# A change to a kernel

A Trainium2 kernel in raw Bass. Each change is traced through the code before it is run; then its result is given, and at the end why.

## The inputs

From the reference program:

~~~python
kernel_name = 'mk_adj_preln_d2_adj_r2_d3e357'
~~~

The reference program's inputs, by name, type and shape:

~~~text
x: float32 [128, 64, 256]
adj: int32 [128, 64, 64]
L0_gnn_attn_w: float32 [3, 512]
L0_gnn_attn_b: float32 [3]
L0_gnn_W1: float32 [3, 256, 1024]
L0_gnn_b1: float32 [3, 1024]
L0_gnn_W2: float32 [3, 1024, 256]
L0_gnn_b2: float32 [3, 256]
L0_gnn_g1: float32 [3, 256]
L0_gnn_beta1: float32 [3, 256]
L0_gnn_g2: float32 [3, 256]
L0_gnn_beta2: float32 [3, 256]
L1_gnn_weights: float32 [2, 256, 256]
L1_gnn_bias: float32 [16, 256]
~~~

## The kernel

This version passes the check below. Parts that the changes do not touch are left out, as marked.

~~~python
from contextlib import ExitStack
import concourse.bass as bass
from concourse import mybir
F32 = mybir.dt.float32
F16 = mybir.dt.float16
I32 = mybir.dt.int32
ALU = mybir.AluOpType
ACT = mybir.ActivationFunctionType
AX_X = mybir.AxisListType.X
P = 128
N = 64
D = 256
K = D // P
F = 4 * D
C = F // P
L = 3
LABELS = 16
R = 4
# ... lines 19 to 21 left out
RING = 4
# ... lines 23 to 25 left out
SA = 16.0
SP = 256.0
SW = 64.0
SL = 16.0
FFN_LAG = 3
class Unit:
    def __init__(self, B, j, units):
        self.B, self.j, self.units = B, j, units
        self.fixed = isinstance(B, int)
        self.p = j // TEAM % L
    def there(self):
        return not self.fixed or 0 <= self.B * TURN + self.j < self.units
    def group(self):
        return self.B * TEAM + (self.j // TURN * TEAM + self.j % TEAM)
    def turns_of_two(self):
        return self.B * (TEAM // 2) + ((self.j // TURN * TEAM + self.j % TEAM) // 2 + 1)
    def ends(self):
        return self.p == L - 1 and self.there()
    def starts(self):
        return self.p == 0 and self.there()
    def done(self, each, n=0):
        if not self.fixed:
            return self.B * (TURN * each) + (self.j * each + n)
        k = self.B * TURN + self.j
        return min(max(k, 0), self.units) * each + (n if self.there() else 0)
def gnn_block(nc, x, adj, adjt_g, attn_w, attn_b, w1, b1, w2, b2, g1, g1_row, beta1, beta1_row, g2, beta2, wl, lab, out):
# ... lines 52 to 56 left out
    with ctx:
        def sb(name, shape, dt=F32):
            return ctx.enter_context(nc.sbuf_tensor(name, shape, dt))
        def psum(name, shape, dt=F32):
            return ctx.enter_context(nc.psum_tensor(name, shape, dt))
        def sem(name):
            return ctx.enter_context(nc.semaphore(name))
        w1_hi = sb("w1_hi", [P, L, K, F], F16)
        w1_lo = sb("w1_lo", [P, L, K, F], F16)
        w2_hi = sb("w2_hi", [P, L, C, D], F16)
        w2_lo = sb("w2_lo", [P, L, C, D], F16)
        wl_hi = sb("wl_hi", [P, K, D], F16)
# ... lines 69 to 75 stand in the diff
        c1_r = sb("c1_r", [P, L, D])
        b2_r = sb("b2_r", [P, L, D])
        g2_r = sb("g2_r", [P, L, D])
        beta2_r = sb("beta2_r", [P, L, D])
        attn_r = sb("attn_r", [P, L, 2, D])
        attn_b_r = sb("attn_b_r", [P, L])
        g1_c = sb("g1_c", [P, L, K])
        g1_s = sb("g1_s", [P, L, K])
        beta1_c = sb("beta1_c", [P, L, K])
        b1_c = sb("b1_c", [P, L, C])
        b1_f = sb("b1_f", [P, L, C])
        ident = sb("ident", [P, P], F16)
        blocks = sb("blocks", [P, P])
        delta = sb("delta", [P, N])
        wl_eye = sb("wl_eye", [P, K, D])
        labels = sb("labels", [P, LABELS // 2])
# ... lines 92 to 98 stand in the diff
        off = [sb(f"off{i}", [P, R, N]) for i in range(TEAM)]
        xs = [sb(f"xs{i}", [P, R, D]) for i in range(3)]
        x_hi = sb("x_hi", [P, R, D], F16)
# ... lines 102 to 104 left out
        diag = sb("diag", [P, R, N])
        score = sb("score", [P, R, N])
        leaky = sb("leaky", [P, R, N])
        row_max = sb("row_max", [P, R])
        shifted = sb("shifted", [P, R, N])
        expd = sb("expd", [P, R, N])
        row_sum = sb("row_sum", [P, R])
        row_sum_s = sb("row_sum_s", [P, R])
        inv_sum = sb("inv_sum", [P, 2, R])
        p_hi = sb("p_hi", [P, R, P], F16)
        p_lo = sb("p_lo", [P, R, P], F16)
# ... lines 116 to 126 left out
        xn = y
# ... lines 128 to 133 left out
        shift = sb("shift", [P, 4, R])
        x2 = [sb(f"x2_{i}", [P, R, D]) for i in range(2)]
        r_hi = sb("r_hi", [P, R, D], F16)
# ... lines 137 to 146 stand in the diff
        ps_s = psum("ps_s", [P, K, ROWS], F16)
# ... lines 148 to 155 stand in the diff
        adj_loaded = sem("adj_loaded")
        x_again_loaded = sem("x_again_loaded")
        adjt_loaded = sem("adjt_loaded")
        stored = sem("stored")
        masks = sem("masks")
        halves_set = sem("halves_set")
        c1_ready = sem("c1_ready")
        rows_scaled = sem("rows_scaled")
        g1s_ready = sem("g1s_ready")
        w1_hi_ready = sem("w1_hi_ready")
        w1_lo_ready = sem("w1_lo_ready")
        w2_hi_ready = sem("w2_hi_ready")
        w2_lo_ready = sem("w2_lo_ready")
        b1_summed = sem("b1_summed")
        b1_ready = sem("b1_ready")
# ... lines 171 to 178 left out
        in_ready = sem("in_ready")
# ... lines 180 to 188 left out
        exp_ready = sem("exp_ready")
        sum_ready = sem("sum_ready")
        sum_scaled = sem("sum_scaled")
        inv_ready = sem("inv_ready")
        p_hi_ready = sem("p_hi_ready")
        p_lo_ready = sem("p_lo_ready")
        p_turned = sem("p_turned")
# ... lines 196 to 221 left out
        xn_ready = sem("xn_ready")
        xg_ready = sem("xg_ready")
        x_ready = sem("x_ready")
        x_again_ready = sem("x_again_ready")
# ... lines 226 to 229 left out
        last_norm = sem("last_norm")
        r_hi_ready = sem("r_hi_ready")
        r_lo_ready = sem("r_lo_ready")
        r_turned = sem("r_turned")
        rt_ready = sem("rt_ready")
        adjt_h_ready = sem("adjt_h_ready")
        onehot_ready = sem("onehot_ready")
        counted = sem("counted")
        counts_ready = sem("counts_ready")
# ... lines 239 to 248 stand in the diff
            with eng.Fori(1, G // TEAM - 1) as B:
                for j in range(TURN):
                    body(B, j)
# ... lines 252 to 255 left out
        block = ctx.enter_context(nc.Block())
        def wait(eng, semaphore, value):
            if not isinstance(value, int) or value > 0:
# ... lines 259 to 275 stand in the diff
                sp.wait_ge(w2_lo_ready, L)
                sp.dma_start(stage2[:, 0:2 * K, :], wl).then_inc(stage2_in, 16)
                sp.dma_start(lab_f[:, :], lab).then_inc(lab_in, 16)
            def body(B, j):
                coming, e, v, a3 = (Unit(B, j + i, U) for i in (4, 3, -1, -3))
                if j == -BEFORE:
                    sp.dma_start(x_in[e.j % 2][:, :, :], x_g[0]).then_inc(x_loaded[e.j % 2], 16)
                if coming.starts():
                    n = coming.group()
                    wait(sp, in_ready, (n - 1) * R)
                    sp.dma_start(x_in[coming.j % 2][:, :, :], x_g[n]).then_inc(x_loaded[coming.j % 2], 16)
                if e.starts():
# ... lines 288 to 302 stand in the diff
                        sp.dma_start(adjt_in[s * N:(s + 1) * N, :], adjt_g[n]).then_inc(adjt_loaded, 16)
                if a3.ends():
                    g = a3.group()
                    sp.wait_ge(result_ready, g * 2 + 2)
                    sp.dma_start(out_g[g], result[:, :, :]).then_inc(stored, 16)
            program(sp, body)
            sp.wait_ge(stored, 16 * G)
        @block.gpsimd
        def _(pool):
# ... lines 312 to 320 left out
            nc.gpsimd.memset(p_hi[:, :, :], 0.0)
            nc.gpsimd.memset(p_lo[:, :, :], 0.0).then_inc(masks, 1)
            pool.wait_ge(masks, 1)
            mark(delta[:, :], [[-1, N]], 0).then_inc(masks, 1)
            pool.wait_ge(masks, 2)
            mark(delta[:, :], [[-1, N]], -N).then_inc(masks, 1)
# ... lines 327 to 339 stand in the diff
                nc.gpsimd.tensor_tensor(shift[:, ln, :], neg_mean[:, ln, :], rstd[:, ln, :], ALU.mult).then_inc(done, 1)
            def body(B, j):
                a2, v, now, w, e = (Unit(B, j + i, U) for i in (-2, -1, 0, 1, 3))
                if e.starts():
                    n = e.group()
                    pool.wait_ge(in_var, n * 2 + 2)
                    wait(pool, in_ready, n * R)
                    scale_and_shift(LN_IN, in_rstd, n * 2 + 1)
                if w.there():
# ... lines 349 to 354 stand in the diff
                    nc.gpsimd.tensor_tensor(x_again[:, :, :], x_again[:, :, :], rows_of(beta2_r, L - 1), ALU.add).then_inc(x_again_ready, 1)
                if w.there():
                    pool.wait_ge(u_var, w.done(2, 2))
# ... lines 358 to 360 left out
                    nc.gpsimd.tensor_tensor(hb[w.j % 2][:, :, :], h[:, :, :], rows_of(g1_r, w.p), ALU.mult).then_inc(hg_ready, 1)
                if v.there():
                    pool.wait_ge(y_var, v.done(2, 2))
                    scale_and_shift(LN_Y, y_rstd, v.done(2, 1))
                if w.there():
                    pool.wait_ge(hg_ready, w.done(1, 1))
                    nc.gpsimd.tensor_tensor(hb[w.j % 2][:, :, :], hb[w.j % 2][:, :, :], rows_of(c1_r, w.p), ALU.add).then_inc(hb_ready, 1)
                if a2.ends():
                    g = a2.group()
# ... lines 370 to 396 stand in the diff
                act.wait_ge(wl_steps, 2)
                nc.scalar.activation(wl_hi[:, :, :], wl_eye[:, :, :], ACT.Copy, scale=SL).then_inc(wl_hi_ready, 1)
                act.wait_ge(lab_in, 16)
# ... lines 400 to 409 stand in the diff
                            act.wait_ge(b1_ready, now.p + 1)
                        act.wait_ge(hidden, now.done(C, c + 1))
                        wait(act, act_lo_ready, now.done(C, c + 1 - RING))
                        nc.scalar.activation(act32[:, c % RING, :], ps_h[c % 2][:, :], ACT.Gelu, bias=b1_f[:, now.p, c:c + 1],
                                             scale=1.0 / (SA * SW)).then_inc(act_ready, 1)
                        act.wait_ge(act_ready, now.done(C, c + 1))
                        wait(act, second, now.done(2 * C, 2 * (c + 1 - RING)))
                        nc.scalar.activation(act_hi[:, c % RING, :], act32[:, c % RING, :], ACT.Copy, scale=SA).then_inc(act_hi_ready, 1)
                    if c == 0 and a3.ends():
                        g = a3.group()
                        act.wait_ge(counted, g + 1)
                        nc.scalar.activation(counts[:, :], ps_counts, ACT.Copy, scale=SL).then_inc(counts_ready, 1)
                    if c == 0 and w.there():
                        act.wait_ge(p_turned, w.done(1, 1))
                        wait(act, mixed, w.done(2))
                        nc.scalar.activation(pt[:, :, :, :].rearrange("p s r i -> p (s r i)"), ps_t[:, :],
                                             ACT.Copy).then_inc(pt_ready, 1)
                    if c == 1 and a3.ends():
                        g = a3.group()
                        act.wait_ge(r_turned, g * 2 + 1)
                        nc.scalar.activation(rt[:, 0, :, :], ps_s[:, :, :], ACT.Copy).then_inc(rt_ready, 1)
# ... lines 431 to 441 stand in the diff
                        act.wait_ge(u_rstd, w.done(2, 2))
                        for r in range(R):
                            nc.scalar.activation(h[:, r, :], u[:, r, :], ACT.Identity, bias=shift[:, LN_U, r:r + 1],
                                                 scale=rstd[:, LN_U, r:r + 1]).then_inc(h_ready, 1)
                    if c == 4 and s.there():
                        act.wait_ge(shift_ready, s.done(1, 1))
                        wait(act, p_lo_ready, s.done(2))
                        nc.scalar.activation(expd[:, :, :], shifted[:, :, :], ACT.Exp).then_inc(exp_ready, 1)
                    if c == 5 and v.there():
# ... lines 451 to 460 left out
                    if c in (1, 2) and e.starts():
                        n = e.group()
                        act.wait_ge(in_rstd, n * 2 + 2)
                        wait(act, u_ready, upto(now, R))
                        for r in HALVES[c - 1]:
                            nc.scalar.activation(xs[j % 3][:, r, :], x_in[e.j % 2][:, r, :], ACT.Relu, bias=shift[:, LN_IN, r:r + 1],
                                                 scale=rstd[:, LN_IN, r:r + 1]).then_inc(in_ready, 1)
                    if c == 7 and a2.ends():
                        g = a2.group()
                        act.wait_ge(last_rstd, g * 2 + 2)
                        wait(act, r_lo_ready, g)
# ... lines 472 to 477 stand in the diff
            dve.wait_ge(masks, 1)
            for s in range(2):
                rows = slice(s * N, (s + 1) * N)
                nc.vector.memset(blocks[rows, rows], 1.0)
                for l in range(LABELS // 2):
                    label = l + s * (LABELS // 2)
# ... lines 484 to 499 stand in the diff
                for s in range(2):
                    wait(dve, wl_steps, s)
                    nc.vector.tensor_tensor(wl_eye[:, :, :], wl_eye[:, :, :], both[:, :, s, :], ALU.add).then_inc(wl_steps, 1)
                dve.wait_ge(wl_hi_ready, 2)
                nc.vector.scalar_tensor_tensor(out=wl_lo[:, :, :], in0=wl_eye[:, :, :], scalar=SL, in1=wl_hi[:, :, :],
                                               op0=ALU.mult, op1=ALU.subtract).then_inc(wl_ready, 1)
                nc.vector.scalar_tensor_tensor(out=lab_lo[:, :], in0=lab_f[:, :], scalar=SL, in1=lab_hi[:, :],
                                               op0=ALU.mult, op1=ALU.subtract).then_inc(wl_ready, 1)
# ... lines 508 to 510 left out
            def aggregate(ln, mv_done, mv_value, var_done, eps=EPS, scale=1.0):
                for r in range(R):
                    nc.vector.bn_aggr(mv[:, ln, r, :], stats[:, ln, r, :]).then_inc(mv_done, 1)
                dve.wait_ge(mv_done, mv_value)
                nc.vector.tensor_scalar(var[:, ln, :], mv[:, ln, :, 1], eps, scale, ALU.add, ALU.mult).then_inc(var_done, 1)
# ... lines 516 to 539 stand in the diff
                                nc.vector.tensor_tensor_reduce(dots_junk[:, i, :], xs[s.j % 3][:, r, :], attn_r[:, s.p, i, :], 1.0 / SA,
                                                               attn_b_r[:, s.p:s.p + 1] if i == 0 else 0.0, ALU.mult, ALU.add,
                                                               s_ij[:, s.j % 2, i, r:r + 1]).then_inc(dots_ready, 1)
                    if c == 1 and s.there():
                        dve.wait_ge(dots_ready, s.done(2 * R, 2 * R))
# ... lines 545 to 557 stand in the diff
                        dve.wait_ge(inv_ready, w.done(1, 1))
                        for r in range(R):
                            if r % 2 == 0:
                                dve.wait_ge(mixed, w.done(2, r // 2 + 1))
                            nc.vector.scalar_tensor_tensor(out=u[:, r, :], in0=ps_a[r // 2][:, r % 2, :],
                                                           scalar=inv_sum[:, w.j % 2, r:r + 1], in1=xs[w.j % 3][:, r, :],
                                                           op0=ALU.mult, op1=ALU.add).then_inc(u_ready, 1)
                        dve.wait_ge(u_ready, w.done(R, R))
                        statistics(LN_U, u, u_stats)
# ... lines 567 to 573 stand in the diff
                                                           in1=hb[v.j % 2][:, 2 * i:2 * i + 2, :], op0=ALU.mult,
                                                           op1=ALU.add).then_inc(y_ready, 1)
                    if c == 3 and s.there():
                        dve.wait_ge(spread, s.done(1, 1))
                        dve.wait_ge(off_ready, s.group() + 1)
                        for r in range(R):
                            nc.vector.scalar_tensor_tensor(out=score[:, r, :], in0=ps_s32[:, r * N:(r + 1) * N],
                                                           scalar=s_ij[:, s.j % 2, 0, r:r + 1], in1=off[s.j % TEAM][:, r, :],
                                                           op0=ALU.add, op1=ALU.add).then_inc(scored, 1)
# ... lines 583 to 593 left out
                    if c == 4 and w.there():
                        dve.wait_ge(h_ready, w.done(R, R))
                        wait(dve, h_turned, w.done(2))
                        nc.vector.tensor_scalar(h_hi[:, :, :], h[:, :, :], SA, None, ALU.mult).then_inc(h_hi_ready, 1)
                        dve.wait_ge(h_hi_ready, w.done(1, 1))
                        nc.vector.scalar_tensor_tensor(out=h_lo[:, :, :], in0=h[:, :, :], scalar=SA, in1=h_hi[:, :, :],
                                                       op0=ALU.mult, op1=ALU.subtract).then_inc(h_lo_ready, 1)
                    if c == 5 and e.starts():
                        n = e.group()
                        dve.wait_ge(adj_loaded, n * 16 + 16)
                        nc.vector.tensor_tensor(adj_f[:, :, :], adj_in[:, :, :], delta[:, :].unsqueeze(1).to_broadcast([P, R, N]),
                                                ALU.add).then_inc(adj_f_ready, 1)
                        dve.wait_ge(adj_f_ready, n + 1)
# ... lines 607 to 613 stand in the diff
                        wait(dve, stored, g * 16)
                        i = c - 5
                        dve.wait_ge(mapped, g * 2 + i + 1)
# ... lines 617 to 649 stand in the diff
                        n = coming.group()
                        dve.wait_ge(x_loaded[coming.j % 2], coming.turns_of_two() * 16)
                        wait(dve, in_rstd, n * 2)
# ... lines 653 to 657 left out
                    if last_step:
                        dve.wait_ge(last_stats, a2.group() * R + R)
                    if entry_step:
                        dve.wait_ge(in_stats, coming.group() * R + R)
                    of, chunk = (v, C - 1) if c == 0 else (now, c - 1)
                    if of.there():
                        dve.wait_ge(act_hi_ready, of.done(C, chunk + 1))
                        nc.vector.scalar_tensor_tensor(out=act_lo[:, chunk % RING, :], in0=act32[:, chunk % RING, :], scalar=SA,
                                                       in1=act_hi[:, chunk % RING, :], op0=ALU.mult,
                                                       op1=ALU.subtract).then_inc(act_lo_ready, 1)
                    if tail_step:
                        aggregate(LN_Y, y_mv, v.done(R, R), y_var)
                    if mix_step:
                        aggregate(LN_U, u_mv, w.done(R, R), u_var, eps=EPS * SA ** 2)
                    if last_step:
# ... lines 673 to 688 stand in the diff
                for k in range(K):
                    for n, (a, b) in enumerate(((w1_hi, 0), (w1_hi, 1), (w1_lo, 0))):
                        mm = nc.tensor.matmul(ps_h[c % 2][:, :], a[:, v.p, k, c * P:(c + 1) * P], ht[v.j % 2][:, b, k, :],
                                              start=(k == 0 and n == 0), stop=(k == K - 1 and n == 2))
                mm.then_inc(hidden, 1)
            def second_product(v, c):
                pe.wait_ge(act_lo_ready, v.done(C, c + 1))
                for r in range(R):
                    if c == 0 and r % 2 == 0:
                        wait(pe, y_ready, v.done(2, r // 2 - 1))
                    for n, (a, b) in enumerate(((act_hi, w2_hi), (act_hi, w2_lo), (act_lo, w2_hi))):
                        mm = nc.tensor.matmul(ps_f[r // 2][:, r % 2, :], a[:, c % RING, r * P:(r + 1) * P], b[:, v.p, c, :],
                                              start=(c == 0 and r % 2 == 0 and n == 0), stop=(c == C - 1 and n == 2),
                                              skip_group_check=True)
                    if r % 2:
                        mm.then_inc(second, 1)
            def turn(to_hi, hi, to_lo, lo, done):
                for to, of in ((to_hi, hi), (to_lo, lo)):
                    for r in range(R):
                        for k in range(K):
                            mm = nc.tensor.transpose(to[:, k, r * P:(r + 1) * P], of[:, r, k * P:(k + 1) * P], ident[:, :])
                    mm.then_inc(done, 1)
            ps_t_k = ps_t[:, :].rearrange("p (k r) -> p k r", k=K)
            pe.wait_ge(masks, MASK_STEPS)
# ... lines 713 to 727 stand in the diff
                    if c == 0 and w.there():
                        pe.wait_ge(p_lo_ready, w.done(2, 2))
                        wait(pe, ht_ready, upto(now, 2))
                        for i, of in enumerate((p_hi, p_lo)):
                            for r in range(R):
                                mm = nc.tensor.transpose(ps_t[:, (i * R + r) * P:(i * R + r + 1) * P], of[:, r, :], ident[:, :])
                        mm.then_inc(p_turned, 1)
                    if c == 1 and a3.ends():
                        g = a3.group()
                        pe.wait_ge(r_lo_ready, g + 1)
                        wait(pe, ht_ready, upto(now, 2))
                        wait(pe, pt_ready, upto(w, 1))
                        turn(ps_s, r_hi, ps_t_k, r_lo, r_turned)
                    if c == 1 and w.there():
# ... lines 742 to 749 left out
                        for r in range(R):
                            for n, (a, b) in enumerate(((0, x_hi), (0, x_lo), (1, x_hi))):
                                mm = nc.tensor.matmul(ps_a[r // 2][:, r % 2, :], pt[:, a, r, :], b[:, r, :],
# ... lines 753 to 762 left out
                    if c in (3, 4) and a3.ends():
# ... lines 764 to 768 left out
                        for r in HALVES[c - 3]:
                            tile = slice(r * P, (r + 1) * P)
                            for n, (a, b) in enumerate(((0, wl_hi), (0, wl_lo), (1, wl_hi))):
                                for k in range(K):
# ... lines 773 to 775 left out
                            mm = nc.tensor.matmul(ps_a[r // 2][:, r % 2, :], counts[:, tile], lab_lo[:, :], start=False, stop=True)
                            if r % 2:
                                mm.then_inc(mapped, 1)
                    if c == 6 and w.there():
                        pe.wait_ge(h_lo_ready, w.done(1, 1))
                        wait(pe, scored, upto(s, R))
                        wait(pe, pt_ready, upto(w, 1))
# ... lines 783 to 788 stand in the diff
                            pe.wait_ge(result_ready, g * 2 - 1)
                        pe.wait_ge(onehot_ready, g * 2 + 2)
                        wait(pe, u_ready, upto(w, R))
                        for l in range(LABELS // 2):
                            mm = nc.tensor.matmul(ps_counts, pick[:, l, :], onehot[:, l, :],
                                                  start=(l == 0), stop=(l == LABELS // 2 - 1))
                        mm.then_inc(counted, 1)
                    if c < FFN_LAG and v.there():
                        second_product(v, c + C - FFN_LAG)
                    if c >= FFN_LAG and now.there():
                        second_product(now, c - FFN_LAG)
            program(pe, body)
def kernel(x, adj, L0_gnn_attn_w, L0_gnn_attn_b, L0_gnn_W1, L0_gnn_b1, L0_gnn_W2, L0_gnn_b2, L0_gnn_g1, L0_gnn_beta1,
# ... lines 802 to 810 left out
    def row(a):
# ... lines 812 to 838 left out
~~~

## The check

Each version is built for the chip and then run in the instruction-level simulator with its race detector on. The run must end, and the outputs must be finite and agree with the reference within bounds. A version can fail by a data race, a semaphore race, a deadlock, NaN or inf, wrong values, a read of memory that it has not written, or a refusal by the build. The simulator fills memory that was never written with NaN and refuses most reads of bytes that still belong to an earlier tile. The race detector takes semaphore waits and drains, with what follows from them, as order. Queue order serves between TensorE's matmuls and transposes, except in the row-tile case below; on another engine it does not order a compute instruction's write after an earlier compute instruction's read, whatever the distance. It also counts as data races, when nothing orders them, two engines on one PSUM bank and 32-partition quadrant, reads included; two matmuls from different row tiles of one tiling mode into one bank and quadrant; and two Pool instructions in which different Q7 cores both read or both write the same 16 partitions, the cores being counted from each operand's start partition. A wait on an engine's compute instruction covers its earlier compute instructions. Most reads of SBUF or PSUM bytes last written under another tensor's name are refused, padding included.

## Change 1, to the kernel above

~~~diff
--- before.py
+++ after.py
@@ -69,7 +69,7 @@
         wl_lo = sb("wl_lo", [P, K, D], F16)
         lab_hi = sb("lab_hi", [LABELS, D], F16)
         lab_lo = sb("lab_lo", [LABELS, D], F16)
-        stage1 = sb("stage1", [P, K, F])
+        stage1 = [sb(f"stage1_{i}", [P, K, F]) for i in range(2)]
         stage2 = sb("stage2", [P, C, D])
         lab_f = sb("lab_f", [LABELS, D])
         g1_r = sb("g1_r", [P, L, D])
@@ -92,7 +92,6 @@
         pick = sb("pick", [P, LABELS // 2, LABELS], F16)
         half = sb("half", [P, R])
         x_in = [sb(f"x_in{i}", [P, R, D]) for i in range(2)]
-        x_again = sb("x_again", [P, R, D])
         adj_in = sb("adj_in", [P, R, N], I32)
         adjt_in = sb("adjt_in", [P, ROWS], I32)
         adj_f = sb("adj_f", [P, R, N])
@@ -137,10 +136,11 @@
         r_lo = sb("r_lo", [P, R, D], F16)
         rt = sb("rt", [P, 2, K, ROWS], F16)
         adjt_h = sb("adjt_h", [P, ROWS], F16)
+        x_again = stage1[1][:, 0, :].rearrange("p (r d) -> p r d", r=R)
         onehot = stage2[:, :, :].bitcast(F16).rearrange("p l (s d) -> p (l s d)", s=2).rearrange("p (l r) -> p l r", r=ROWS)
         counts = sb("counts", [LABELS, ROWS], F16)
-        last_n = stage1[:, 0, :].rearrange("p (r d) -> p r d", r=R)
-        result = stage1[:, 1, :].rearrange("p (r d) -> p r d", r=R)
+        last_n = stage1[0][:, 0, :].rearrange("p (r d) -> p r d", r=R)
+        result = stage1[0][:, 1, :].rearrange("p (r d) -> p r d", r=R)
         ps_h = [psum(f"ps_h{i}", [P, ROWS]) for i in range(2)]
         ps_f = [psum(f"ps_f{i}", [P, 2, D]) for i in range(2)]
         ps_a = [psum(f"ps_a{i}", [P, 2, D]) for i in range(2)]
@@ -148,8 +148,10 @@
         ps_t = psum("ps_t", [P, 2 * ROWS], F16)
         ps_s32 = ps_s[:, :, :].rearrange("p k r -> p (k r)").bitcast(F32)
         ps_counts = ps_a[0][0:LABELS, :, :].rearrange("p s d -> p (s d)")
-        consts_in = sem("consts_in")
-        stage1_in = sem("stage1_in")
+        columns_in = sem("columns_in")
+        attn_in = sem("attn_in")
+        rows_in = sem("rows_in")
+        stage1_in = [sem(f"stage1_in{i}") for i in range(2)]
         stage2_in = sem("stage2_in")
         lab_in = sem("lab_in")
         x_loaded = [sem(f"x_loaded{i}") for i in range(2)]
@@ -239,10 +241,10 @@
         mapped = sem("mapped")
         result_ready = sem("result_ready")
         MASK_STEPS = 6
-        CONSTS = 10
         HALVES = (range(0, R // 2), range(R // 2, R))
         U = G * L
         BEFORE, AFTER = 3, 3
+        W1_SLOTS, W2_SLOTS, LAST_MAP_SLOT = {0: 1, 2: 2}, {1: 1, 3: 2}, 5
         def program(eng, body):
             for j in range(-BEFORE, TURN):
                 body(0, j)
@@ -259,17 +261,21 @@
                 eng.wait_ge(semaphore, value)
         @block.sync
         def _(sp):
-            def load_constants():
+            def load_columns():
                 for tile, row in ((g1_c, g1), (beta1_c, beta1), (b1_c, b1)):
-                    sp.dma_start(tile[:, :, :], row).then_inc(consts_in, 16)
-                sp.dma_start(attn_r[:, :, :, :].rearrange("p l s d -> p (l s d)"), attn_w.to_broadcast([P, L * 2 * D])).then_inc(consts_in, 16)
-                sp.dma_start(attn_b_r[:, :], attn_b.to_broadcast([P, L])).then_inc(consts_in, 16)
+                    sp.dma_start(tile[:, :, :], row).then_inc(columns_in, 16)
+            def load_attention():
+                sp.dma_start(attn_r[:, :, :, :].rearrange("p l s d -> p (l s d)"), attn_w.to_broadcast([P, L * 2 * D])).then_inc(attn_in, 16)
+                sp.dma_start(attn_b_r[:, :], attn_b.to_broadcast([P, L])).then_inc(attn_in, 16)
+            def load_rows():
                 for tile, row in ((g1_r, g1_row), (c1_r, beta1_row), (b2_r, b2), (g2_r, g2), (beta2_r, beta2)):
-                    sp.dma_start(tile[:, :, :].rearrange("p l d -> p (l d)"), row.to_broadcast([P, L * D])).then_inc(consts_in, 16)
-            def load_layer(l):
-                wait(sp, w1_lo_ready, K * l)
-                wait(sp, b1_summed, l)
-                sp.dma_start(stage1[:, :, :], w1[l].rearrange("(k p) f -> p k f", p=P)).then_inc(stage1_in, 16)
+                    sp.dma_start(tile[:, :, :].rearrange("p l d -> p (l d)"), row.to_broadcast([P, L * D])).then_inc(rows_in, 16)
+            def load_w1(l):
+                if l >= 2:
+                    sp.wait_ge(w1_lo_ready, K * (l - 1))
+                    sp.wait_ge(b1_summed, l - 1)
+                sp.dma_start(stage1[l % 2][:, :, :], w1[l].rearrange("(k p) f -> p k f", p=P)).then_inc(stage1_in[l % 2], 16)
+            def load_w2(l):
                 wait(sp, w2_lo_ready, l)
                 sp.dma_start(stage2[:, :, :], w2[l].rearrange("(c p) d -> p c d", p=P)).then_inc(stage2_in, 16)
             def load_last_map():
@@ -288,15 +294,22 @@
                     n = e.group()
                     wait(sp, adj_f_ready, n)
                     sp.dma_start(adj_in[:, :, :], adj_g[n]).then_inc(adj_loaded, 16)
-                if j == -BEFORE:
-                    load_constants()
-                if j < 0:
-                    load_layer(j + BEFORE)
-                if e.fixed and B == 0 and j == 0:
+                if j == -3:
+                    load_columns()
+                    load_attention()
+                    load_w1(0)
+                    load_w2(0)
+                    load_w1(1)
+                    load_rows()
+                if j == -2:
+                    load_w1(2)
+                if e.fixed and B == 0 and j in W2_SLOTS:
+                    load_w2(W2_SLOTS[j])
+                if e.fixed and B == 0 and j == LAST_MAP_SLOT:
                     load_last_map()
                 if v.ends():
                     n = v.group()
-                    wait(sp, x_ready, Unit(B, j - 2, U).done(1, 1))
+                    wait(sp, x_ready, Unit(B, j - 2, U).done(2, 2))
                     sp.dma_start(x_again[:, :, :], x_g[n]).then_inc(x_again_loaded, 16)
                     wait(sp, adjt_h_ready, n)
                     for s in range(2):
@@ -327,13 +340,9 @@
             mark(ident[:, :], [[-1, P]], 0).then_inc(masks, 1)
             mark(wl_eye[:, 0, :], [[-1, D]], 0).then_inc(masks, 1)
             mark(wl_eye[:, 1, :], [[-1, D]], P).then_inc(masks, 1)
-            pool.wait_ge(consts_in, 16 * CONSTS)
-            nc.gpsimd.tensor_tensor(c1_r[:, :, :], c1_r[:, :, :], b2_r[:, :, :], ALU.add).then_inc(c1_ready, 1)
-            pool.wait_ge(c1_ready, 1)
-            pool.wait_ge(rows_scaled, 2)
             pool.wait_ge(masks, MASK_STEPS)
-            def rows_of(tile, l):
-                return tile[:, l, :].unsqueeze(1).to_broadcast([P, R, D])
+            def rows_of(tile, l, tiles=R):
+                return tile[:, l, :].unsqueeze(1).to_broadcast([P, tiles, D])
             def scale_and_shift(ln, done, value):
                 nc.gpsimd.tensor_tensor(rstd[:, ln, :], var[:, ln, :], half[:, :], ALU.pow).then_inc(done, 1)
                 pool.wait_ge(done, value)
@@ -349,6 +358,11 @@
                     pool.wait_ge(x_hi_ready, w.done(1, 1))
                     wait(pool, mixed, w.done(2))
                     nc.gpsimd.tensor_tensor(x_lo[:, :, :], xs[w.j % 3][:, :, :], x_hi[:, :, :], ALU.subtract).then_inc(x_lo_ready, 1)
+                if j == -1:
+                    pool.wait_ge(rows_in, 16 * 5)
+                    nc.gpsimd.tensor_tensor(c1_r[:, :, :], c1_r[:, :, :], b2_r[:, :, :], ALU.add).then_inc(c1_ready, 1)
+                    pool.wait_ge(c1_ready, 1)
+                    pool.wait_ge(rows_scaled, 2)
                 if v.ends():
                     g = v.group()
                     pool.wait_ge(x_again_loaded, g * 16 + 16)
@@ -370,27 +384,30 @@
                     pool.wait_ge(last_var, g * 2 + 2)
                     scale_and_shift(LN_LAST, last_rstd, g * 2 + 1)
                 if v.there():
-                    pool.wait_ge(xn_ready, v.done(R, R))
                     if v.p < L - 1:
                         to, rest = xs[j % 3], rows_of(beta2_r, v.p)
                         wait(pool, u_ready, upto(now, R))
                     else:
                         to, rest = x2[v.j % 2], x_again[:, :, :]
                         wait(pool, result_ready, (v.group() - 1) * 2)
-                    nc.gpsimd.tensor_tensor(to[:, :, :], xn[:, :, :], rows_of(g2_r, v.p), ALU.mult).then_inc(xg_ready, 1)
-                    pool.wait_ge(xg_ready, v.done(1, 1))
-                    if v.p == L - 1:
-                        pool.wait_ge(x_again_ready, v.group() + 1)
-                    nc.gpsimd.tensor_tensor(to[:, :, :], to[:, :, :], rest, ALU.add).then_inc(x_ready, 1)
+                    for i in range(2):
+                        half_rows = slice(2 * i, 2 * i + 2)
+                        pool.wait_ge(xn_ready, v.done(R, R // 2 * (i + 1)))
+                        nc.gpsimd.tensor_tensor(to[:, half_rows, :], xn[:, half_rows, :], rows_of(g2_r, v.p, 2), ALU.mult).then_inc(xg_ready, 1)
+                        pool.wait_ge(xg_ready, v.done(2, i + 1))
+                        if v.p == L - 1 and i == 0:
+                            pool.wait_ge(x_again_ready, v.group() + 1)
+                        nc.gpsimd.tensor_tensor(to[:, half_rows, :], to[:, half_rows, :], rest[:, half_rows, :], ALU.add).then_inc(x_ready, 1)
             program(pool, body)
         @block.scalar
         def _(act):
-            def prepare(l):
+            def prepare_w1(l):
                 act.wait_ge(g1s_ready, 1)
-                act.wait_ge(stage1_in, 16 * (l + 1))
+                act.wait_ge(stage1_in[l % 2], 16 * (l // 2 + 1))
                 for k in range(K):
-                    nc.scalar.activation(w1_hi[:, l, k, :], stage1[:, k, :], ACT.Copy,
+                    nc.scalar.activation(w1_hi[:, l, k, :], stage1[l % 2][:, k, :], ACT.Copy,
                                          scale=g1_s[:, l, k:k + 1]).then_inc(w1_hi_ready, 1)
+            def prepare_w2(l):
                 act.wait_ge(stage2_in, 16 * (l + 1))
                 nc.scalar.activation(w2_hi[:, l, :, :], stage2[:, :, :], ACT.Copy, scale=SW).then_inc(w2_hi_ready, 1)
             def prepare_last():
@@ -400,10 +417,6 @@
                 nc.scalar.activation(lab_hi[:, :], lab_f[:, :], ACT.Copy, scale=SL).then_inc(wl_hi_ready, 1)
             def body(B, j):
                 a3, a2, v, now, w, s, e = (Unit(B, j + i, U) for i in (-3, -2, -1, 0, 1, 2, 3))
-                if j < 0:
-                    prepare(j + BEFORE)
-                if now.fixed and B == 0 and j == 1:
-                    prepare_last()
                 for c in range(C):
                     if now.there():
                         if now.fixed and c == 0:
@@ -431,11 +444,11 @@
                         act.wait_ge(r_turned, g * 2 + 2)
                         nc.scalar.activation(rt[:, 1, :, :].rearrange("p k r -> p (k r)"), ps_t[:, :],
                                              ACT.Copy).then_inc(rt_ready, 1)
-                    if c == 2 and s.there():
+                    if c == 1 and s.there():
                         if s.p == 0:
                             act.wait_ge(in_ready, s.group() * R + R)
                         else:
-                            act.wait_ge(x_ready, a2.done(1, 1))
+                            act.wait_ge(x_ready, a2.done(2, 2))
                         wait(act, mixed, s.done(2))
                         nc.scalar.activation(x_hi[:, :, :], xs[s.j % 3][:, :, :], ACT.Copy).then_inc(x_hi_ready, 1)
                     if c == 3 and w.there():
@@ -472,6 +485,19 @@
                         for r in range(R):
                             nc.scalar.activation(last_n[:, r, :], x2[a2.j % 2][:, r, :], ACT.Relu, bias=shift[:, LN_LAST, r:r + 1],
                                                  scale=rstd[:, LN_LAST, r:r + 1]).then_inc(last_norm, 1)
+                        act.wait_ge(last_norm, g * R + R)
+                        wait(act, r_turned, g * 2)
+                        nc.scalar.activation(r_hi[:, :, :], last_n[:, :, :], ACT.Copy).then_inc(r_hi_ready, 1)
+                    if c == 3 and j == -BEFORE:
+                        prepare_w1(0)
+                        prepare_w2(0)
+                    if c == 7 and now.fixed and B == 0:
+                        if j in W1_SLOTS:
+                            prepare_w1(W1_SLOTS[j])
+                        if j in W2_SLOTS:
+                            prepare_w2(W2_SLOTS[j])
+                        if j == LAST_MAP_SLOT:
+                            prepare_last()
             program(act, body)
         @block.vector
         def _(dve):
@@ -484,16 +510,20 @@
                     nc.vector.memset(labels[rows, l:l + 1], float(label))
                     set_last = nc.vector.memset(pick[rows, l, label:label + 1], 1.0)
             set_last.then_inc(halves_set, 1)
-            def prepare(l):
+            dve.wait_ge(masks, MASK_STEPS)
+            dve.wait_ge(halves_set, 1)
+            def prepare_w1(l):
                 for k in range(K):
                     dve.wait_ge(w1_hi_ready, K * l + k + 1)
-                    nc.vector.scalar_tensor_tensor(out=w1_lo[:, l, k, :], in0=stage1[:, k, :], scalar=g1_s[:, l, k:k + 1],
+                    nc.vector.scalar_tensor_tensor(out=w1_lo[:, l, k, :], in0=stage1[l % 2][:, k, :], scalar=g1_s[:, l, k:k + 1],
                                                    in1=w1_hi[:, l, k, :], op0=ALU.mult, op1=ALU.subtract).then_inc(w1_lo_ready, 1)
-                dve.wait_ge(b1_summed, l + 1)
-                nc.vector.tensor_tensor(b1_f[:, l, :], ps_f[0][:, 0, 0:C], b1_c[:, l, :], ALU.add).then_inc(b1_ready, 1)
+            def prepare_w2(l):
                 dve.wait_ge(w2_hi_ready, l + 1)
                 nc.vector.scalar_tensor_tensor(out=w2_lo[:, l, :, :], in0=stage2[:, :, :], scalar=SW, in1=w2_hi[:, l, :, :],
                                                op0=ALU.mult, op1=ALU.subtract).then_inc(w2_lo_ready, 1)
+            def prepare_b1(l):
+                dve.wait_ge(b1_summed, l + 1)
+                nc.vector.tensor_tensor(b1_f[:, l, :], ps_f[0][:, 0, l * C:(l + 1) * C], b1_c[:, l, :], ALU.add).then_inc(b1_ready, 1)
             def prepare_last():
                 dve.wait_ge(stage2_in, 16 * (L + 1))
                 both = stage2[:, 0:2 * K, :].rearrange("p (k s) o -> p k s o", s=2)
@@ -516,24 +546,46 @@
                 nc.vector.tensor_scalar(neg_mean[:, ln, :], mv[:, ln, :, 0], -1.0, None, ALU.mult).then_inc(var_done, 1)
             def body(B, j):
                 a3, a2, v, now, w, s, e = (Unit(B, j + i, U) for i in (-3, -2, -1, 0, 1, 2, 3))
-                if j < 0:
-                    if j == -BEFORE:
-                        dve.wait_ge(halves_set, 1)
-                        dve.wait_ge(masks, MASK_STEPS)
-                        dve.wait_ge(consts_in, 16 * CONSTS)
-                        nc.vector.tensor_scalar(g1_s[:, :, :], g1_c[:, :, :], SW, None, ALU.mult).then_inc(g1s_ready, 1)
-                        dve.wait_ge(g1s_ready, 1)
-                        for row in (g2_r, beta2_r):
-                            nc.vector.tensor_scalar(row[:, 0:L - 1, :], row[:, 0:L - 1, :], SA, None, ALU.mult).then_inc(rows_scaled, 1)
-                    prepare(j + BEFORE)
-                if now.fixed and B == 0 and j == 1:
-                    prepare_last()
                 for c in range(C):
+                    if c == 0 and a3.ends():
+                        g = a3.group()
+                        wait(dve, r_turned, g * 2)
+                        dve.wait_ge(r_hi_ready, g + 1)
+                        nc.vector.tensor_tensor(r_lo[:, :, :], last_n[:, :, :], r_hi[:, :, :], ALU.subtract).then_inc(r_lo_ready, 1)
+                    if c in (0, 4) and a2.ends():
+                        g = a2.group()
+                        if c == 0:
+                            dve.wait_ge(adjt_loaded, g * 32 + 32)
+                            nc.vector.tensor_copy(adjt_h[:, :], adjt_in[:, :]).then_inc(adjt_h_ready, 1)
+                            dve.wait_ge(adjt_h_ready, g + 1)
+                            wait(dve, counted, g)
+                        for l in range(LABELS // 4) if c == 0 else range(LABELS // 4, LABELS // 2):
+                            one = nc.vector.tensor_scalar(onehot[:, l, :], adjt_h[:, :], labels[:, l:l + 1], None, ALU.is_equal)
+                        one.then_inc(onehot_ready, 1)
+                    if c == 6 and s.there():
+                        dve.wait_ge(exp_ready, s.done(1, 1))
+                        wait(dve, p_turned, s.done(1))
+                        nc.vector.tensor_reduce(row_sum[:, :], expd[:, :, :], AX_X, ALU.add).then_inc(sum_ready, 1)
+                        for i in range(2):
+                            rows = slice(i * N, (i + 1) * N)
+                            nc.vector.tensor_scalar(p_hi[rows, :, rows], expd[rows, :, :], SP, None, ALU.mult).then_inc(p_hi_ready, 1)
+                        for i in range(2):
+                            rows = slice(i * N, (i + 1) * N)
+                            dve.wait_ge(p_hi_ready, s.done(2, i + 1))
+                            nc.vector.scalar_tensor_tensor(out=p_lo[rows, :, rows], in0=expd[rows, :, :], scalar=SP,
+                                                           in1=p_hi[rows, :, rows], op0=ALU.mult,
+                                                           op1=ALU.subtract).then_inc(p_lo_ready, 1)
+                        dve.wait_ge(sum_ready, s.done(1, 1))
+                        nc.vector.tensor_scalar(row_sum_s[:, :], row_sum[:, :], SP, None, ALU.mult).then_inc(sum_scaled, 1)
+                        dve.wait_ge(sum_scaled, s.done(1, 1))
+                        nc.vector.reciprocal(inv_sum[:, s.j % 2, :], row_sum_s[:, :]).then_inc(inv_ready, 1)
+                    if c == 0 and j == -2:
+                        dve.wait_ge(attn_in, 16 * 2)
                     if c in (0, 1) and s.there():
                         if s.p == 0:
-                            dve.wait_ge(in_ready, s.group() * R + R)
+                            dve.wait_ge(in_ready, s.group() * R + R // 2 * (c + 1))
                         else:
-                            dve.wait_ge(x_ready, a2.done(1, 1))
+                            dve.wait_ge(x_ready, a2.done(2, c + 1))
                         for r in HALVES[c]:
                             for i in range(2):
                                 wait(dve, dots_ready, s.done(2 * R, 2 * r + i - 1))
@@ -545,13 +597,6 @@
                         wait(dve, spread, s.done(1))
                         nc.vector.tensor_tensor(diag[:, :, :], delta[:, :].unsqueeze(1).to_broadcast([P, R, N]),
                                                 s_ij[:, s.j % 2, 1, :].unsqueeze(2).to_broadcast([P, R, N]), ALU.mult).then_inc(diag_ready, 1)
-                    if c == 0 and a3.ends():
-                        g = a3.group()
-                        dve.wait_ge(last_norm, g * R + R)
-                        wait(dve, r_turned, g * 2)
-                        nc.vector.tensor_copy(r_hi[:, :, :], last_n[:, :, :]).then_inc(r_hi_ready, 1)
-                        dve.wait_ge(r_hi_ready, g + 1)
-                        nc.vector.tensor_tensor(r_lo[:, :, :], last_n[:, :, :], r_hi[:, :, :], ALU.subtract).then_inc(r_lo_ready, 1)
                     mix_step = c == 2 and w.there()
                     if mix_step:
                         wait(dve, hg_ready, w.done(1))
@@ -567,7 +612,7 @@
                     tail_step = c == 3 and v.there()
                     if tail_step:
                         dve.wait_ge(hb_ready, v.done(1, 1))
-                        wait(dve, xg_ready, v.done(1))
+                        wait(dve, xg_ready, v.done(2))
                         for i in range(2):
                             dve.wait_ge(second, v.done(2 * C, 2 * C - 1 + i))
                             nc.vector.scalar_tensor_tensor(out=y[:, 2 * i:2 * i + 2, :], in0=ps_f[i][:, :, :], scalar=1.0 / (SA * SW),
@@ -607,7 +652,7 @@
                         nc.vector.tensor_scalar(off[e.j % TEAM][:, :, :], adj_f[:, :, :], 0.0, MASKED, ALU.is_le, ALU.mult).then_inc(off_ready, 1)
                     last_step = c == 5 and a2.ends()
                     if last_step:
-                        dve.wait_ge(x_ready, a2.done(1, 1))
+                        dve.wait_ge(x_ready, a2.done(2, 2))
                         statistics(LN_LAST, x2[a2.j % 2], last_stats)
                     if c in (5, 6) and a3.ends():
                         g = a3.group()
@@ -617,33 +662,6 @@
                         nc.vector.scalar_tensor_tensor(out=result[:, 2 * i:2 * i + 2, :], in0=ps_a[i][:, :, :],
                                                        scalar=1.0 / (SL * SL), in1=x2[a3.j % 2][:, 2 * i:2 * i + 2, :],
                                                        op0=ALU.mult, op1=ALU.add).then_inc(result_ready, 1)
-                    if c in (4, 7) and a2.ends():
-                        g = a2.group()
-                        if c == 4:
-                            dve.wait_ge(adjt_loaded, g * 32 + 32)
-                            nc.vector.tensor_copy(adjt_h[:, :], adjt_in[:, :]).then_inc(adjt_h_ready, 1)
-                            dve.wait_ge(adjt_h_ready, g + 1)
-                            wait(dve, counted, g)
-                        for l in range(LABELS // 4) if c == 4 else range(LABELS // 4, LABELS // 2):
-                            one = nc.vector.tensor_scalar(onehot[:, l, :], adjt_h[:, :], labels[:, l:l + 1], None, ALU.is_equal)
-                        one.then_inc(onehot_ready, 1)
-                    if c == 6 and s.there():
-                        dve.wait_ge(exp_ready, s.done(1, 1))
-                        wait(dve, p_turned, s.done(1))
-                        nc.vector.tensor_reduce(row_sum[:, :], expd[:, :, :], AX_X, ALU.add).then_inc(sum_ready, 1)
-                        for i in range(2):
-                            rows = slice(i * N, (i + 1) * N)
-                            nc.vector.tensor_scalar(p_hi[rows, :, rows], expd[rows, :, :], SP, None, ALU.mult).then_inc(p_hi_ready, 1)
-                        for i in range(2):
-                            rows = slice(i * N, (i + 1) * N)
-                            dve.wait_ge(p_hi_ready, s.done(2, i + 1))
-                            nc.vector.scalar_tensor_tensor(out=p_lo[rows, :, rows], in0=expd[rows, :, :], scalar=SP,
-                                                           in1=p_hi[rows, :, rows], op0=ALU.mult,
-                                                           op1=ALU.subtract).then_inc(p_lo_ready, 1)
-                        dve.wait_ge(sum_ready, s.done(1, 1))
-                        nc.vector.tensor_scalar(row_sum_s[:, :], row_sum[:, :], SP, None, ALU.mult).then_inc(sum_scaled, 1)
-                        dve.wait_ge(sum_scaled, s.done(1, 1))
-                        nc.vector.reciprocal(inv_sum[:, s.j % 2, :], row_sum_s[:, :]).then_inc(inv_ready, 1)
                     coming = Unit(B, j + 4, U) if c == 7 else e
                     entry_step = c == 7 and coming.starts() or j == -BEFORE and c == 0
                     if entry_step:
@@ -673,16 +691,36 @@
                         aggregate(LN_LAST, last_mv, a2.group() * R + R, last_var, scale=SL ** -2)
                     if entry_step:
                         aggregate(LN_IN, in_mv, coming.group() * R + R, in_var, scale=SA ** -2)
+                    if c == 3 and j == -BEFORE:
+                        dve.wait_ge(columns_in, 16 * 3)
+                        nc.vector.tensor_scalar(g1_s[:, :, :], g1_c[:, :, :], SW, None, ALU.mult).then_inc(g1s_ready, 1)
+                        dve.wait_ge(g1s_ready, 1)
+                        prepare_w1(0)
+                    if c == 3 and j == -2:
+                        prepare_b1(0)
+                        prepare_w2(0)
+                        prepare_b1(1)
+                    if c == 4 and j == -1:
+                        dve.wait_ge(rows_in, 16 * 5)
+                        for row in (g2_r, beta2_r):
+                            nc.vector.tensor_scalar(row[:, 0:L - 1, :], row[:, 0:L - 1, :], SA, None, ALU.mult).then_inc(rows_scaled, 1)
+                        prepare_b1(2)
+                    if c == 7 and now.fixed and B == 0:
+                        if j in W1_SLOTS:
+                            prepare_w1(W1_SLOTS[j])
+                        if j in W2_SLOTS:
+                            prepare_w2(W2_SLOTS[j])
+                        if j == LAST_MAP_SLOT:
+                            prepare_last()
             program(dve, body)
         @block.tensor
         def _(pe):
             def prepare(l):
-                pe.wait_ge(consts_in, 16 * CONSTS)
-                pe.wait_ge(stage1_in, 16 * (l + 1))
-                wait(pe, b1_ready, l)
+                pe.wait_ge(columns_in, 16 * 3)
+                pe.wait_ge(stage1_in[l % 2], 16 * (l // 2 + 1))
                 for c in range(C):
                     for k in range(K):
-                        mm = nc.tensor.matmul(ps_f[0][:, 0, c:c + 1], stage1[:, k, c * P:(c + 1) * P], beta1_c[:, l, k:k + 1],
+                        mm = nc.tensor.matmul(ps_f[0][:, 0, l * C + c:l * C + c + 1], stage1[l % 2][:, k, c * P:(c + 1) * P], beta1_c[:, l, k:k + 1],
                                               start=(k == 0), stop=(k == K - 1))
                 mm.then_inc(b1_summed, 1)
             def first_product(v, c):
@@ -713,15 +751,13 @@
             pe.wait_ge(halves_set, 1)
             def body(B, j):
                 a3, a2, v, now, w, s, e = (Unit(B, j + i, U) for i in (-3, -2, -1, 0, 1, 2, 3))
-                if j < 0:
-                    prepare(j + BEFORE)
                 for c in range(C):
                     if now.there():
                         if c == 0:
                             pe.wait_ge(ht_ready, now.done(2, 2))
                             if now.fixed and B == 0:
-                                pe.wait_ge(w1_lo_ready, K * L)
-                                pe.wait_ge(w2_lo_ready, L)
+                                pe.wait_ge(w1_lo_ready, K * (now.p + 1))
+                                pe.wait_ge(w2_lo_ready, now.p + 1)
                                 pe.wait_ge(b1_ready, L)
                         wait(pe, act_ready, now.done(C, c - 1))
                         first_product(now, c)
@@ -783,6 +819,8 @@
                         if a3.ends():
                             pe.wait_ge(rt_ready, a3.group() * 2 + 2)
                         turn(ps_s, h_hi, ps_t_k, h_lo, h_turned)
+                    if (j, c) in ((-3, 3), (-2, 3), (-1, 3)):
+                        prepare(j + 3)
                     if c == 7 and a2.ends():
                         g = a2.group()
                         if a3.ends():
~~~

### Trace

**Step 1. The diff, hunk by hunk.**
- `stage1` becomes two tensors `stage1_0/1`, and the separate `x_again` tensor goes.
- `x_again` becomes a view of `stage1[1][:, 0, :]`; `last_n` and `result` become views of `stage1[0]`.
- `consts_in` and `stage1_in` split into `columns_in`, `attn_in`, `rows_in` and `stage1_in[2]`. Slot tables are added.
- SP: new load order, and the `x_again` reload waits on `x_ready` at two per unit.
- Pool: the `c1_r` sum and the `rows_scaled` wait move into body `j == -1`; `to = xn*g2 + rest` runs in halves.
- ACT: preparation moves to c=3 and c=7, x_hi moves to c=1, and ACT now writes `r_hi`.
- DVE: r_lo, onehot and softmax blocks move to the head of the loop; preparation moves to c=3, 4 and 7; b1 reads columns `l*C:(l+1)*C` of `ps_f[0]`.
- PE: `prepare` writes those columns and loses `wait(pe, b1_ready, l)`; it runs at (j,c) = (-3,3), (-2,3), (-1,3). Its weight waits become per layer.

**Step 2. Constants.** TEAM and TURN are not printed. `s` (j+2) reads what `a2` (j-2) made, and `xs[j % 3]` written for v=j-1 must be the slot of unit v.j+TEAM, so TEAM=4 and TURN=12. C=8, K=2, R=4. Space: one [P,2,1024] fp32 buffer is added (8192 bytes per partition) and `x_again` is removed (4096), a growth of 4 KiB. The total cannot be formed from the printed lines.

**Step 3. Staging buffers.** Layers 0 and 2 use `stage1[0]`, with waits 16 and 32. Layer 1 uses `stage1[1]`, with wait 16. Can `load_w1(2)` overwrite layer 0 early? It waits for `w1_lo_ready` 2, which follows both w1_hi reads, and for `b1_summed` 1. Every reader is covered. `x_again` is first loaded at j=9 (v=8) after `x_ready` for unit 7, 16. That chain passes through DVE work long after `prepare_w1(1)` at j=0, c=7. The view has R·D = 1024 = F elements under the same tensor name.

**Step 4. `ps_f[0]` at j=-3 and j=-2.** At (-3,3) PE `prepare(0)` writes columns 0..7 and raises `b1_summed` to 1. At DVE (-2,3), `prepare_b1(0)` waits `b1_summed` ≥ 1 and reads `ps_f[0][:, 0, 0:8]`. At PE (-2,3), `prepare(1)` writes columns 8..15 of `ps_f[0]`. Does anything hold this write behind the DVE read? `prepare` now waits only for `columns_in` 48 and `stage1_in[1]` 16, both raised by DMAs. SP issues those at j=-3 with no wait on b1. The removed `wait(pe, b1_ready, l)` was the line that ordered them.

**Step 5. Could another PE wait order it?** At j=-2 only s=0 and e=1 are there, so PE has the spread product, which needs `diag_ready` from DVE c=1. That comes before DVE reaches `prepare_b1(0)` at the end of c=3. Spread's own wait lines are left out. A wait on a DVE result after c=3 would instead form a cycle, since DVE `prepare_b1(1)` waits for `b1_summed` 2 in the same step. In the other direction, `b1_summed` ≥ 1 is met by `prepare(0)`, so the read does not follow `prepare(1)` either.

The columns differ, but `ps_f[0]` is [P,2,256] fp32, 2048 bytes, one bank, and all 128 partitions are used on both sides. The Trainium skill's PSUM page says that two engines collide on one bank and quadrant even at disjoint columns. This pair is unordered.

**Step 6. `prepare(2)` against `prepare_b1(1)`.** At j=-1, c=0 PE waits `p_lo_ready` 2, which DVE produces at j=-2, c=6, after b1(1) was issued at c=3. A wait on an engine's compute instruction covers its earlier compute instructions, so this pair is ordered.

**Step 7. Values in `ps_f[0]`.** Does each `start` harm other columns? It clears bits over the bank, not data, and each column's k=0 and k=1 products are adjacent. The sums survive.

**Step 8. The moved Pool wait, j=-1.** w=0 is there. Pool does x_lo, then `pool.wait_ge(rows_scaled, 2)`, and only afterwards `pool.wait_ge(u_var, 2)` and the LN_U scale. The line naming `u_rstd` is left out, but it belongs after that wait. DVE at j=-1 raises `rows_scaled` at the end of c=4. At the head of c=4 it waits `h_ready` 4. ACT makes h only after `act.wait_ge(u_rstd, 2)`. Hence Pool waits on DVE, DVE on ACT and ACT on Pool: a cycle, on the evident reading of the left-out line. It is reached one unit after the pair in step 4.

**Step 9. Start-up at j=-3.** Can DVE c=0 stall? `masks` 6 comes from Pool, which no longer waits for DVE in its prologue. `in_var`, `in_rstd` and `in_ready` then follow. ACT c=3 waits `g1s_ready`, which DVE c=3 raises after `columns_in` 48. The flow reaches j=-2.

**Step 10. Halves and r_hi.** `xg_ready` and `x_ready` count two per unit, and the waits read `done(2, ...)`. For `s.p > 0`, dots at c=0 and c=1 read rows 0-1 and 2-3 after c+1 halves. `r_hi` on ACT waits `last_norm` and `r_turned` g·2; DVE `r_lo` waits `r_hi_ready`. The `last_n` rewrite is held by `r_lo_ready`. These close.

**Step 11. onehot and last map.** The map uses `stage2` at slot 5; onehot first writes at j=10 on the same DVE queue, after `prepare_last` has waited on ACT's `wl_hi` results. `adjt_in` is loaded at j=9 and waited for as g·32+32. No failure appears here.

**Step 12. Weighing.** Two faults stand. The unordered `ps_f[0]` pair, a DVE read of b1(0) against the PE write of b1(1), occurs at j=-2 with both accesses executing. The Pool/DVE/ACT cycle stops the run at j=-1. A detector working by semaphore order should meet the bank conflict first. If bank conflicts at disjoint columns went unreported, the run would be expected to hang instead. The forecast is a data race.

Verdict before the run: it fails with a data race (chance of passing: 3 in 100).

### Result

The version failed with a data race.

~~~text
PsumBankConflict: PSUM bank conflict (core 0): DVE READ(ps_f0) and the earlier PE WRITE(ps_f0) both use PSUM bank 2, partitions 0-31, and nothing orders them: the earlier instruction is PE instruction #31 and engine DVE is only synchronized with PE instructions through #17.
Prior Instruction I-10217 :  PE Matmult out=[dt.float32@ps_f0_set+14:[[512, 128], [1, 1]]] in=[dt.float32@beta1_c_set+3:[[6, 128], [1, 1]], dt.float32@stage1_1_set+1792:[[2048, 128], [1, 128]]] start_tensor_calc=False stop_tensor_calc=True tile_size=(128, 128) tile_position=(0, 0) 
Current Instruction I-5195 : DVE TensorTensor wait:S[b1_summed]>=1 out=[dt.float32@b1_f_set:[[24, 128], [1, 8]]] in=[dt.float32@ps_f0_set:[[512, 128], [1, 8]], dt.float32@b1_c_set:[[24, 128], [1, 8]]] op=AluOpType.add  update:S[b1_ready]++1
~~~

## Trying a fix

Step 4 found it: PE #31 is `prepare(1)` writing `ps_f0` column 14, unordered with the `prepare_b1(0)` read after `b1_summed` 1; `wait(pe, b1_ready, l)` must return. Step 8's likely cycle is mended too: Pool takes `rows_scaled` only after its `hb` work.

~~~diff
--- before.py
+++ after.py
@@ -363,5 +363,4 @@
                     nc.gpsimd.tensor_tensor(c1_r[:, :, :], c1_r[:, :, :], b2_r[:, :, :], ALU.add).then_inc(c1_ready, 1)
                     pool.wait_ge(c1_ready, 1)
-                    pool.wait_ge(rows_scaled, 2)
                 if v.ends():
                     g = v.group()
@@ -380,4 +379,6 @@
                     pool.wait_ge(hg_ready, w.done(1, 1))
                     nc.gpsimd.tensor_tensor(hb[w.j % 2][:, :, :], hb[w.j % 2][:, :, :], rows_of(c1_r, w.p), ALU.add).then_inc(hb_ready, 1)
+                if j == -1:
+                    pool.wait_ge(rows_scaled, 2)
                 if a2.ends():
                     g = a2.group()
@@ -719,4 +720,5 @@
                 pe.wait_ge(columns_in, 16 * 3)
                 pe.wait_ge(stage1_in[l % 2], 16 * (l // 2 + 1))
+                wait(pe, b1_ready, l)
                 for c in range(C):
                     for k in range(K):
~~~

`prepare(1)` now follows the `b1_ready` 1 of `prepare_b1(0)`, which needs only `b1_summed` 1, so no cycle forms if spread precedes `prepare(1)` on PE, as #17 against #31 suggests. Pool's wait moves past the LN_U and `hb` work and still precedes the first `g2_r` read at j=1. Later steps, never reached in the failed run, may hide another race through left-out lines; a pass is likelier. Chance of passing: 75 in 100.

The patched version passed the check.

The run confirms that `wait(pe, b1_ready, l)` cures the reported pair; the patched version was not run on a chip. The moved `rows_scaled` wait was not tested alone, so step 8's cycle, read from left-out lines, is unproven. The order of spread was inferred too. With the patch `prepare(1)` again waits for the layer-0 read. A separate bank for layer 1, such as `ps_f[1]` for both its write and its read, would be another place to mend.

## Why change 1 failed

The deciding rule is in the message and in the Trainium skill's PSUM page: two engines on one bank and 32-partition quadrant need an order, disjoint columns included. Before the change `wait(pe, b1_ready, l)` in `prepare` supplied it. A chip is exposed too: that page measured `PSUM_COLLISION`, status 1004 and mostly wrong data for colliding reads when the streams overlap. Whether they would overlap here was not tried on a chip.

The trace in hindsight. Steps 4 and 5 decided it, and both hold. With `prepare(0)` as 16 matmuls and one for spread, numbered from #1, #17 is spread, which DVE waits for at c=3, and #31 is the 14th matmul of `prepare(1)`; that count is inferred, as spread's lines are left out. The failed run settles that disjoint columns are reported. It ended before the cycle of step 8 could show, and that cycle leans on the left-out line that raises `u_rstd`. In the patched version Pool waits for `rows_scaled` after its LN_U work, so no such cycle can form there. Step 2's TEAM and TURN are inferred.

To carry over. When a change drops the wait that ordered two engines' accesses to PSUM and separates the two by columns instead, check whether the columns share a 2 KiB bank and a 32-partition quadrant. If they do, some other chain of waits or drains must still order the two accesses; otherwise they need different banks or quadrants.
